# A change to a kernel

A Trainium2 kernel in raw Bass. Each change is traced through the code before it is run; then its result is given, and at the end why.

## The inputs

The reference program's inputs, by name, type and shape:

~~~text
x: float32 [16, 128, 128]
cond_1024: float32 [16, 128]
L0_cond_Wx: float32 [128, 512]
L0_cond_Wh: float32 [128, 512]
L0_cond_b: float32 [512]
L0_attn_Wq: float32 [128, 16, 64]
L0_attn_Wkv_down: float32 [128, 32]
L0_attn_Wk_up: float32 [32, 16, 64]
L0_attn_Wv_up: float32 [32, 16, 64]
L0_attn_Wout: float32 [16, 64, 128]
L0_cond2_Wz: float32 [256, 128]
L0_cond2_bz: float32 [128]
L0_cond2_Wr: float32 [256, 128]
L0_cond2_br: float32 [128]
L0_cond2_Wh: float32 [256, 128]
L0_cond2_bh: float32 [128]
L0_cond2_Wp: float32 [128, 128]
L0_cond2_bp: float32 [128]
L0_ffn_gate_w: float32 [8, 128]
L0_ffn_w1: float32 [8, 128, 512]
L0_ffn_b1: float32 [8, 512]
L0_ffn_w2: float32 [8, 512, 128]
L0_ffn_b2: float32 [8, 128]
~~~

## The kernel

This version passes the check below. Parts that the changes do not touch are left out, as marked.

~~~python
import numpy as np
import concourse.bass as bass
from concourse import mybir
from contextlib import ExitStack
B, T, D = 16, 128, 128
H, HD, LD = 16, 64, 32
E, F = 8, 512
GS = 8
TOK = GS * B
NG = T // GS
TB = 16
NBLK = T // TB
HQ = 4
HG = H // HQ
NU = B // 2
FC = F // 128
NEG = -1.0e30
SH = 256.0
SW = 256.0
SP = SH * SW
W1_STEP = (17, 18, 19, 20, 21, 22, 23, 25)
LAG = 30
LAST = T + LAG
O_S, O_T, O_V = 2, 4, 5
O_P = (10, 13)
NVIS = NBLK + 1
# ... lines 27 to 35 stand in the diff
def half_at(k):
    for h, o in enumerate(O_P):
        q, r = divmod(k - o, TB)
        if r == 0 and 1 <= q <= NBLK:
            return 2 * (q - 1) + h
    return None
def latents_at(k):
    return k // GS - 1 if k % GS == 0 and GS <= k <= T else None
def visit_of(i):
    return (i + 1) // 2, 0 if i == 0 else (i - 1) % 2
def tiles_of(m):
# ... lines 47 to 53 stand in the diff
    groups = {}
    for m in range(NVIS):
# ... lines 56 to 59 left out
        elif m == NVIS - 2:
            for e in range(E):
                groups.setdefault((up_step(m, e) + 3, "A"), []).extend((m, e, tg) for tg in range(n))
        else:
            for at, slot, (e, tg) in DOWNS:
                if tg < n:
# ... lines 66 to 71 stand in the diff
        UP_AT.setdefault(up_step(_m, _e), []).append((_m, _e))
DOWN_AT = down_groups()
ORDER = {}
for _at in sorted(DOWN_AT):
    for _d in DOWN_AT[_at]:
# ... lines 77 to 82 stand in the diff
    f32 = mybir.dt.float32
    f16 = mybir.dt.float16
# ... lines 85 to 87 left out
    AX = mybir.AxisListType
    ctx = ExitStack()
    with ctx:
        def sb(name, shape, dt=f32):
            return ctx.enter_context(nc.sbuf_tensor(name, shape, dt))
        def pb(name, shape, dt=f32):
            return ctx.enter_context(nc.psum_tensor(name, shape, dt))
        def sem(name):
            return ctx.enter_context(nc.semaphore(name))
        ident = sb("ident", [128, 128])
# ... lines 98 to 103 left out
        bias = sb("bias", [128, 2, 128])
# ... lines 105 to 127 left out
        gateW = sb("gateW", [128, E])
        tri = sb("tri", [128, E, E])
# ... lines 130 to 134 left out
        x1T = sb("x1T", [128, T * B])
# ... lines 136 to 138 left out
        g8 = sb("g8", [128, T + 2, B])
        gp = g8[:, T, :]
# ... lines 141 to 150 left out
        gB = sb("gB", [128, B])
        gC = sb("gC", [128, B])
# ... lines 153 to 164 stand in the diff
        hid = sb("hid", [128, NHID, FC, 2 * TOK])
        early = hid[0:HD, :, :, :].rearrange("p s c t -> p (s c t)")
        WqT = early[:, 0:2048].rearrange("p (h d) -> p h d", h=H)
# ... lines 168 to 185 stand in the diff
        pG = pb("pG", [128, 4, GS, B])
        pS = pb("pS", [128, 512])
        pV = pb("pV", [128, 512])
        pC = pb("pC", [128, 512])
        pH = [pb(f"pH{n}", [128, 512]) for n in range(2)]
# ... lines 191 to 203 left out
        cleared = sem("cleared")
# ... lines 205 to 241 left out
        g_prop = sem("g_prop")
        g_p = sem("g_p")
        lat_mm = sem("lat_mm")
        lat_done = sem("lat_done")
        lat_split = sem("lat_split")
        latn_done = sem("latn_done")
# ... lines 248 to 251 left out
        s_mm = sem("s_mm")
        mx_done = sem("mx_done")
# ... lines 254 to 259 stand in the diff
        ot_done = sem("ot_done")
        proj_mm = sem("proj_mm")
        x1_done = sem("x1_done")
        r_mm = sem("r_mm")
        r_copy = sem("r_copy")
        r_low = sem("r_low")
        r_th = sem("r_th")
# ... lines 267 to 273 stand in the diff
        acc_done = sem("acc_done")
        stored = [sem(f"stored{n}") for n in range(6)]
        block = ctx.enter_context(nc.Block())
        def whole(t):
# ... lines 278 to 284 stand in the diff
        V_ = pV[:, 0:256].rearrange("p (j c) -> p j c", j=4)
        def seq(t, p, h):
            return t[:, :].rearrange("p (t b) -> p t b", b=B)[:, TB * p:TB * (p + 1), 8 * h:8 * h + 8].rearrange("p t b -> p b t")
        def bank_of(slot):
# ... lines 289 to 292 left out
        def _(sp):
# ... lines 294 to 317 left out
            for m in range(NVIS - 3, NVIS):
                for tg in range(2):
                    used = slots_used(m, tg) + (tg < len(tiles_of(m)))
                    if used:
                        sp.wait_ge(stored[2 * (m % 3) + tg], 16 * used)
        @block.gpsimd
        def _(pool):
            pool.memset(whole(bias), 0.0).then_inc(cleared, 1)
            pool.memset(whole(gscale), 0.0).then_inc(cleared, 1)
            pool.memset(whole(ind32), 0.0).then_inc(cleared, 1)
            pool.memset(whole(b2), 0.0).then_inc(cleared, 1)
            pool.memset(whole(lT), 0.0).then_inc(cleared, 1)
            pool.wait_ge(loaded_i, 3 * 16)
            pool.tensor_copy(whole(ind), whole(ind32)).then_inc(set_ind, 1)
# ... lines 332 to 340 stand in the diff
                pool.memset(onesP[q:q + 1, :], 1.0).then_inc(set_ones, 1)
            pool.wait_ge(set_ones, 4)
            def split_latents(G):
                c = slice(GS * G, GS * G + GS)
                pool.wait_ge(lat_done, G + 1)
                pool.tensor_copy(lathi[:, :, c], latT[:, :, c]).then_inc(lat_split, 1)
                pool.wait_ge(lat_split, 2 * G + 1)
                pool.tensor_tensor(latlo[:, :, c], latT[:, :, c], lathi[:, :, c], ALU.subtract).then_inc(lat_split, 1)
                pool.wait_ge(lat_split, 2 * G + 2)
            def spread_queries(n):
# ... lines 351 to 353 left out
                if n == 0:
                    pool.wait_ge(cleared, NCLEAR)
                if n >= 2:
                    pool.wait_ge(s_mm, n - 1)
                for q in range(HQ):
                    r = slice(32 * q, 32 * q + 32)
                    pool.tensor_copy(qbd[r, n % 2, :, :, q, :],
# ... lines 361 to 371 stand in the diff
                    split_latents(latents_at(k))
                n = unit_at(k, O_S)
                if unit_at(k + 1, O_S) is not None and (n is None or n + 1 != unit_at(k + 1, O_S)):
# ... lines 375 to 382 stand in the diff
                return nc.tensor.matmul(o, lhsT=lhsT, rhs=rhs, start=start, stop=stop, skip_group_check=True)
            def flat(t):
                return t.rearrange("p a b -> p (a b)")
# ... lines 386 to 403 stand in the diff
                mm(pL[:, :, :, :].rearrange("p g s b -> p (g s b)"), biasP[:, 0, :], ind[:, :], start=True)
                if G == 0:
                    pe.wait_ge(set_lwx, 2)
                    pe.wait_ge(loaded_x0, 16)
                if G == 1:
                    pe.wait_ge(loaded_x, 16)
                for g in range(4):
                    mm(pL[:, g, :, :].rearrange("p s b -> p (s b)"), lWx[:, g, :], xT[:, G * TOK:(G + 1) * TOK])
            def l_step(t):
# ... lines 413 to 420 left out
                for g in range(4):
                    last = mm(pL[:, g, s, :], lWhi[:, g, :], hlo[:, t, :])
                last.then_inc(l_gates, 1)
            def lat_q(G, k):
                hi, lo = (flat(t[:, GS * G + 1:GS * G + GS + 1, :]) for t in (hhi, hlo))
                pe.wait_ge(l_lo, GS * G + GS)
                if G == 0:
# ... lines 428 to 438 stand in the diff
                mm(M, Wkvdlo[:, :], hi).then_inc(lat_mm, 1)
                before_c(k)
                for g in range(HG):
                    Y, heads = pC[:, TOK * g:TOK * (g + 1)], slice(128 * g, 128 * (g + 1))
                    mm(Y, Wqkhi[:, heads], hi, start=True)
                    mm(Y, Wqkhi[:, heads], lo)
                    last = mm(Y, Wqklo[:, heads], hi)
                last.then_inc(q_mm, 1)
            def scores(n):
                p, u = divmod(n, NU)
                L = keys(p)
# ... lines 450 to 453 left out
                if n:
                    pe.wait_ge(exp_done, 4 * n)
                mm(S_of(L)[:, :, L - TB:L], ident16[:, :], cmask[:, :, :], start=True)
                for j in range(4):
                    b = 2 * u + j // 2
                    S = S_of(L)[:, j, :]
                    mm(S, flat(qbd[:, n % 2, 0, j, :, :]), lathi[:, b, 0:L])
                    mm(S, flat(qbd[:, n % 2, 0, j, :, :]), latlo[:, b, 0:L])
                    last = mm(S, flat(qbd[:, n % 2, 1, j, :, :]), lathi[:, b, 0:L])
# ... lines 463 to 487 stand in the diff
                if hh == 0:
                    pe.wait_ge(set_vo, 1)
                before_c(k)
                for g in range(HG):
                    o = OT[:, hh % 2, :, :, :].rearrange("p u (b g) (c t) -> p u b g c t", g=2, c=2)[:, :, :, g // 2, g % 2, :]
                    last = mm(pC[:, 0:TOK], Wvo[:, g, :], o.rearrange("p u b t -> p (u b) t"), start=(g == 0))
                last.then_inc(proj_mm, 1)
            def g_fill(G):
                if G == 0:
                    pe.wait_ge(set_gru, 8)
                else:
                    pe.wait_ge(g_c, GS * G)
                pe.wait_ge(x1_done, 2 * (G // 2) + 2)
                mm(pG[:, :, :, :].rearrange("p g s b -> p (g s b)"), biasP[:, 1, :], ind[:, :], start=True)
                for g in range(3):
                    mm(pG[:, g, :, :].rearrange("p s b -> p (s b)"), gWx[:, g, :], x1T[:, G * TOK:(G + 1) * TOK])
            def g_step(t):
# ... lines 505 to 509 left out
                else:
# ... lines 511 to 515 left out
                    for g in range(2):
                        last = mm(pG[:, g, s, :], gWhi[:, g, :], glo[:, t - 1, :])
                last.then_inc(g_rz, 1)
            def g_candidate(t):
                pe.wait_ge(g_rh, t + 1)
                W = gW1 if t % 4 == 0 else gW2
                mm(pG[:, 2, t % GS, :], W[:, 2, :], gRZ[:, 0, :]).then_inc(g_cand, 1)
            def g_propagate(t):
                pe.wait_ge(g_h, t + 1)
# ... lines 525 to 538 stand in the diff
                W = len(tiles) * TOK
                pe.wait_ge(g_lo, GS * (tiles[-1] + 1))
                if n >= 2:
                    pe.wait_ge(gelu, 2 * (n - 1))
                hi, lo = (flat(t[:, GS * tiles[0]:GS * (tiles[-1] + 1), :]) for t in (ghi, glo))
                for c in range(2):
                    Y, cols = pH[cp][:, 256 * c:256 * c + W], slice(128 * (2 * cp + c), 128 * (2 * cp + c + 1))
                    mm(Y, w1hi[:, e, cols], hi, start=(c == 0))
                    mm(Y, w1hi[:, e, cols], lo)
                    last = mm(Y, w1lo[:, e, cols], hi)
                last.then_inc(up_mm, 1)
            def experts_down(k, slot):
                for at, (m, e, tg) in enumerate(DOWN_AT[(k, slot)]):
                    n = ORDER[(m, e, tg)]
                    pe.wait_ge(gelu, 4 * (E * m + e + 1))
# ... lines 554 to 556 left out
                    if at == 0:
                        before = [ORDER[d] for (j, sl), ds in DOWN_AT.items() if sl == slot and j < k for d in ds]
                        if before:
                            pe.wait_ge(acc_done, max(before) + 1)
# ... lines 561 to 568 stand in the diff
                        last = mm(Y, hid[:, e % NHID, c, TOK * tg:TOK * (tg + 1)], w2[:, e, c, :])
                    last.then_inc(down_mm, 1)
# ... lines 571 to 577 left out
            for k in range(STEPS):
                t, g = k, k - LAG
# ... lines 580 to 585 stand in the diff
                    keep_warm(k, 3)
                if half_at(k) is not None and k % TB == O_P[1]:
                    project(half_at(k), k)
                if latents_at(k) is not None and k % TB == 0:
                    lat_q(latents_at(k), k)
                if (k, "A") in DOWN_AT:
                    experts_down(k, "A")
                if 0 <= g < T:
# ... lines 594 to 614 stand in the diff
                    lat_q(latents_at(k), k)
                if half_at(k) is not None and k % TB != O_P[1]:
# ... lines 617 to 622 stand in the diff
                    pe.wait_ge(loaded_fold, 4 * 16)
                    for h in range(H):
                        last = mm(pH[0][:, LD * h:LD * (h + 1)], WqT[:, h, :], WkT[:, h, :], start=True)
                    last.then_inc(fold_qk, 1)
                if k == 2:
                    for h in range(H):
# ... lines 629 to 636 stand in the diff
                    scores(unit_at(k, O_S))
                if k < LAG:
                    keep_warm(k, 0 if k in (1, 2) else 2)
        @block.scalar
        def _(act):
            A = nc.scalar.activation
            act.dma_start(whole(h0T), a["h0T"]).then_inc(loaded_h, 16)
            act.dma_start(xT[:, 0:TOK], a["xT"][:, 0:TOK]).then_inc(loaded_x0, 16)
# ... lines 645 to 700 left out
            def q_copy(G):
                par, t0 = (G // 2) % 2, GS * (G % 2)
                act.wait_ge(q_mm, G + 1)
                if G >= 4:
                    act.wait_ge(qbd_done, HQ * NU * (G // 2 - 1))
                A(qh[:, par, 0, :, :, t0:t0 + GS], pC[:, :].rearrange("p (g s b) -> p b g s", g=HG, b=B),
                  ACT.Copy, scale=1.0 / SP).then_inc(q_hi, 1)
            def exps(n):
                L = keys(n // NU)
# ... lines 710 to 724 stand in the diff
                if n == 0:
                    act.wait_ge(loaded_moe, 4 * 16)
                if cp == 0 and E * m + e >= NHID:
                    act.wait_ge(down_mm, max(ORDER[(m - 1, e, tg)] for tg in range(len(tiles_of(m - 1)))) + 1)
                W = TOK * len(tiles_of(m))
                for c in range(2):
                    A(hid[:, e % NHID, 2 * cp + c, 0:W], pH[cp][:, 256 * c:256 * c + W], ACT.Gelu,
                      bias=b1[:, e, 2 * cp + c:2 * cp + c + 1], scale=1.0 / SP).then_inc(gelu, 1)
            for k in range(STEPS):
                t, g = k, k - LAG
                if 0 <= g < T:
                    act.wait_ge(g_rz, g + 1)
# ... lines 737 to 776 stand in the diff
            dve.wait_ge(set_bias, 2)
            V.tensor_copy(whole(biasP), whole(bias)).then_inc(set_bias, 1)
            dve.wait_ge(set_bias, 3)
            V.tensor_tensor(bias[64:128, :, :], bias[64:128, :, :], biasP[64:128, :, :], ALU.subtract).then_inc(set_bias, 1)
            dve.wait_ge(set_bias, 4)
            V.tensor_copy(biasP[64:128, :, :], bias[64:128, :, :]).then_inc(set_bias, 1)
            dve.wait_ge(set_bias, 5)
            V.tensor_tensor(bias[96:128, :, :], bias[96:128, :, :], biasP[96:128, :, :], ALU.subtract).then_inc(set_lo, 1)
# ... lines 785 to 787 left out
            for g, half in zip(GATE, HALVES):
                last = V.scalar_tensor_tensor(lWlo[:, g, :], lWh[:, g, :], half * SW, lWhi[:, g, :], ALU.mult, ALU.subtract)
            last.then_inc(set_lo, 1)
            V.scalar_tensor_tensor(hlo[:, 0, :], h0T[:, :], SH, hhi[:, 0, :], ALU.mult, ALU.subtract).then_inc(set_lo, 1)
            def setup(k):
# ... lines 793 to 810 left out
                if k - 1 in W1_STEP:
                    e = W1_STEP.index(k - 1)
                    dve.wait_ge(set_w1hi, e + 1)
                    V.scalar_tensor_tensor(w1lo[:, e, :], w1[:, e, :], SW, w1hi[:, e, :], ALU.mult, ALU.subtract).then_inc(set_w1, 1)
                if k == 4:
                    V.tensor_copy(cmask[:, :, :], mask32[:, :].unsqueeze(1).to_broadcast([128, 4, TB])).then_inc(set_mask, 1)
            def lat_copy(G):
                dve.wait_ge(lat_mm, G + 1)
                if G == 0:
# ... lines 820 to 847 stand in the diff
            def turn_values(n):
                hh, u = divmod(n, 4)
                dve.wait_ge(on_done, n + 1)
                if hh >= 2:
                    dve.wait_ge(proj_mm, hh - 1)
                V.transpose(OT[:, hh % 2, u, :, :], On[:, :, :]).then_inc(ot_done, 1)
            def add_x(hh):
                p, h = divmod(hh, 2)
                dve.wait_ge(proj_mm, hh + 1)
                if hh == 0:
                    dve.wait_ge(loaded_x, 16)
                    dve.wait_ge(loaded_x0, 16)
                V.tensor_tensor(seq(x1T, p, h), pC[:, 0:TOK].rearrange("p (b t) -> p b t", b=8), seq(xT, p, h),
# ... lines 861 to 916 stand in the diff
                    at = T if g % 4 == 0 else g - 1
                    prev, last = g8[:, at, :], T + 1
                    dve.wait_ge(g_tanh, g + 1)
                    V.scalar_tensor_tensor(gRZ[:, :, :], gT[:, :, :], 1.0, g8[:, at:last + 1:last - at, :],
                                           ALU.add, ALU.mult).then_inc(g_rh, 1)
                    V.scalar_tensor_tensor(gA[:, :], gT[:, 1, :], -1.0, prev, ALU.add, ALU.mult).then_inc(g_a, 1)
                if unit_at(k - 1, O_S) is not None:
                    maximum(unit_at(k - 1, O_S))
                if half_at(k) is not None and k % TB == O_P[1]:
                    add_x(half_at(k))
                if 0 <= g < T:
                    dve.wait_ge(g_c, g + 1)
                    V.tensor_tensor(gB[:, :], gRZ[:, 1, :], gC[:, :], ALU.mult).then_inc(g_b, 1)
                    dve.wait_ge(g_b, g + 1)
                    keep = -SH / 2 if g % 4 == 0 else -0.5
                    V.scalar_tensor_tensor(ghi[:, g, :], gA[:, :], keep, gB[:, :], ALU.mult, ALU.add).then_inc(g_hi, 1)
# ... lines 933 to 952 stand in the diff
                    V.tensor_tensor(hfull[:, :], oK[:, :], lC[:, :], ALU.mult).then_inc(l_h, 1)
# ... lines 954 to 975 stand in the diff
    import concourse.bacc as _bacc
    from concourse.bass_utils import run_bass_kernel_spmd as _run
    x = {k: np.asarray(v) for k, v in inputs.items()}
# ... lines 979 to 1020 left out
~~~

## The check

Each version is built for the chip and then run in the instruction-level simulator with its race detector on. The run must end, and the outputs must be finite and agree with the reference within bounds. A version can fail by a data race, a semaphore race, a deadlock, NaN or inf, wrong values, a read of memory that it has not written, or a refusal by the build. The simulator fills memory that was never written with NaN and refuses most reads of bytes that still belong to an earlier tile.

## Change 1, to the kernel above

~~~diff
--- before.py
+++ after.py
@@ -27,9 +27,9 @@
 WARM_END = 42
 NHID = 8
 UPS = tuple(42 + e for e in range(E))
-DOWNS = ((46, "A", (0, 0)), (47, "A", (0, 1)), (49, "A", (1, 0)), (50, "A", (1, 1)), (50, "B", (2, 0)), (50, "B", (2, 1)),
-         (51, "A", (3, 0)), (51, "B", (3, 1)), (51, "B", (4, 0)), (52, "A", (4, 1)), (52, "B", (5, 0)), (53, "B", (5, 1)),
-         (54, "B", (6, 0)), (57, "B", (6, 1)), (59, "B", (7, 0)), (60, "B", (7, 1)))
+DOWNS = ((46, "A", (0, 0)), (47, "A", (1, 0)), (48, "B", (2, 0)), (49, "A", (3, 0)), (50, "A", (4, 0)), (50, "B", (0, 1)),
+         (51, "A", (1, 1)), (51, "B", (2, 1)), (52, "A", (3, 1)), (52, "B", (4, 1)), (53, "B", (5, 0)), (54, "B", (5, 1)),
+         (55, "B", (6, 0)), (57, "B", (6, 1)), (59, "B", (7, 0)), (60, "B", (7, 1)))
 def unit_at(k, o):
     q, u = divmod(k - o, TB)
     return NU * (q - 1) + u if u < NU and 1 <= q <= NBLK else None
@@ -47,7 +47,10 @@
     return [i for i in (2 * m - 1, 2 * m) if 0 <= i < NG]
 def route_step(i):
     m, tg = visit_of(i)
-    return LAST if i == NG - 1 else TB * m + (38 if i == 2 * m else 30)
+    return LAST if i == NG - 1 else TB * m + (30 if i < 2 * m else 44 if 0 < i < NG - 2 else 38)
+def route_stages(i):
+    at = route_step(i)
+    return (at, at + 1, at + 2, at + 2, at + 2) if i >= NG - 2 else (at + 1, at + 2, at + 3, at + 4, at + 5)
 def up_step(m, e):
     return LAST + e if m == NVIS - 1 else 150 + e if m == NVIS - 2 else TB * m + UPS[e]
 def down_groups():
@@ -66,6 +69,7 @@
                     groups.setdefault((TB * m + at, slot), []).append((m, e, tg))
     return groups
 ROUTES = {route_step(i): i for i in range(NG)}
+FIRST, THS, SOFT, PICK, GATES = ({route_stages(i)[n]: i for i in range(NG)} for n in range(5))
 UP_AT = {}
 for _m in range(NVIS):
     for _e in range(E):
@@ -77,6 +81,9 @@
         ORDER[_d] = len(ORDER)
 STEP_OF = {ORDER[_d]: _at for (_at, _slot), _ds in DOWN_AT.items() for _d in _ds}
 STEPS = LAST + 3 + E
+def turned_at(k):
+    n = unit_at(k, O_T)
+    return (n, "C" if n % NU == NU - 1 else "H") if n is not None else None
 def slots_used(m, tg):
     return len([n for n in range(m) if n % 3 == m % 3 and tg < len(tiles_of(n))])
 def build(nc, a, out):
@@ -153,12 +160,14 @@
         latT = sb("latT", [128, B, T])
         lathi = sb("lathi", [128, B, T], f16)
         latlo = sb("latlo", [128, B, T], f16)
-        latN = sb("latN", [128, B, LD + 1])
+        latNhi = sb("latNhi", [128, B, LD + 1], f16)
+        latNlo = sb("latNlo", [128, B, LD + 1], f16)
         qh = sb("qh", [128, 2, 2, B, HG, TB], f16)
         qbd = sb("qbd", [128, 2, 2, 4, HQ, 32], f16)
         mx = sb("mx", [128, 4])
-        P = sb("P", [128, 3, 4, 128])
-        PTs = sb("PTs", [128, 2, 4, 128])
+        P = sb("P", [128, 2, 4, 128])
+        PThi = sb("PThi", [128, 2, 4, 128], f16)
+        PTlo = sb("PTlo", [128, 2, 4, 128], f16)
         rs = sb("rs", [128, 4])
         On = sb("On", [128, 4, LD])
         OT = sb("OT", [128, 2, 4, 4, 32])
@@ -168,18 +177,18 @@
         Wout = early[:, 2048:4096].rearrange("p (h d) -> p h d", h=H)
         WkT = early[:, 4096:4608].rearrange("p (h c) -> p h c", h=H)
         WvT = early[:, 4608:5120].rearrange("p (h c) -> p h c", h=H)
-        lg = sb("lg", [128, E])
-        lmax = sb("lmax", [128, 1])
-        low = sb("low", [128, E])
-        th = sb("th", [128, E])
+        lg = sb("lg", [128, 2, E])
+        lmax = sb("lmax", [128, 2, 1])
+        low = sb("low", [128, 2, E])
+        th = sb("th", [128, 2, E])
         spare = sb("spare", [128, 2])
-        eq = sb("eq", [128, E, E])
-        gt = sb("gt", [128, E, E])
-        rank = sb("rank", [128, E])
-        den = sb("den", [128, E])
-        ex = sb("ex", [128, E])
-        picked = sb("picked", [128, E])
-        sums = sb("sums", [128, 4])
+        eq = sb("eq", [128, 2, E, E])
+        gt = sb("gt", [128, 2, E, E])
+        rank = sb("rank", [128, 2, E])
+        den = sb("den", [128, 2, E])
+        ex = sb("ex", [128, 2, E])
+        picked = sb("picked", [128, 2, E])
+        sums = sb("sums", [128, 2, 4])
         gates = sb("gates", [128, 2, 2, E])
         acc = sb("acc", [128, 3, 2, D])
         pL = pb("pL", [128, 4, GS, B])
@@ -254,6 +263,7 @@
         exp_done = sem("exp_done")
         pt_mm = sem("pt_mm")
         pt_done = sem("pt_done")
+        pt_split = sem("pt_split")
         o_mm = sem("o_mm")
         rs_done = sem("rs_done")
         on_done = sem("on_done")
@@ -267,7 +277,7 @@
         r_cmp = sem("r_cmp")
         r_rank = sem("r_rank")
         r_ranked = sem("r_ranked")
-        route = sem("route")
+        route = [sem(f"route{n}") for n in range(2)]
         up_mm = sem("up_mm")
         gelu = sem("gelu")
         down_mm = sem("down_mm")
@@ -278,7 +288,7 @@
             return t[tuple(slice(None) for _ in t.shape)]
         GATE = (slice(0, 3), slice(3, 4))
         HALVES = (0.5, 1.0)
-        NCLEAR = 10
+        NCLEAR = 11
         PARTS = (0, 64, 96)
         def S_of(L):
             return pS[:, :].rearrange("p (j t) -> p j t", j=4)[:, :, 0:L]
@@ -332,9 +342,10 @@
             pool.memset(whole(P), 0.0).then_inc(cleared, 1)
             pool.memset(whole(qbd), 0.0).then_inc(cleared, 1)
             pool.memset(whole(latT), 0.0).then_inc(cleared, 1)
-            pool.memset(latN[:, :, LD:LD + 1], 1.0).then_inc(cleared, 1)
+            pool.memset(latNhi[:, :, LD:LD + 1], 1.0).then_inc(cleared, 1)
+            pool.memset(latNlo[:, :, LD:LD + 1], 0.0).then_inc(cleared, 1)
             pool.memset(g8[:, T + 1, :], SH / 2).then_inc(cleared, 1)
-            assert NCLEAR == 10
+            assert NCLEAR == 11
             pool.memset(whole(onesP), 0.0).then_inc(set_ones, 1)
             pool.wait_ge(set_ones, 1)
             for q in PARTS:
@@ -361,11 +372,12 @@
                                      qh[r, p % 2, :, 2 * u:2 * u + 2, :, :].rearrange("p l b (g c) t -> p l (b g) (c t)", g=2)).then_inc(qbd_done, 1)
                 pool.wait_ge(qbd_done, HQ * (n + 1))
             def rank_experts(n):
+                e, g = eq[:, n % 2, :, :], gt[:, n % 2, :, :]
                 pool.wait_ge(r_cmp, 2 * n + 1)
-                pool.tensor_tensor(eq[:, :, :], eq[:, :, :], tri[:, :, :], ALU.mult).then_inc(r_rank, 1)
+                pool.tensor_tensor(e, e, tri[:, :, :], ALU.mult).then_inc(r_rank, 1)
                 pool.wait_ge(r_cmp, 2 * n + 2)
                 pool.wait_ge(r_rank, 2 * n + 1)
-                pool.tensor_tensor(gt[:, :, :], gt[:, :, :], eq[:, :, :], ALU.add).then_inc(r_rank, 1)
+                pool.tensor_tensor(g, g, e, ALU.add).then_inc(r_rank, 1)
                 pool.wait_ge(r_rank, 2 * n + 2)
             for k in range(STEPS):
                 if latents_at(k) is not None:
@@ -375,8 +387,8 @@
                     spread_queries(unit_at(k + 1, O_S))
                 if unit_at(k + 2, O_S) is not None and unit_at(k + 1, O_S) is not None:
                     spread_queries(unit_at(k + 2, O_S))
-                if k in ROUTES:
-                    rank_experts(ROUTES[k])
+                if k in FIRST:
+                    rank_experts(FIRST[k])
         @block.tensor
         def _(pe):
             def mm(o, lhsT, rhs, start=False, stop=True):
@@ -386,18 +398,16 @@
             def keep_warm(k, n):
                 for _ in range(n):
                     mm((pY if k < 5 else pH[0])[:, :], still[:, 0:128], still[:, :], start=True)
-            def bank_c(nq, npj, nr):
+            def before_c(k):
+                nq = len([j for j in range(k) if latents_at(j) is not None])
+                npj = len([j for j in range(k) if half_at(j) is not None])
+                turned = [turned_at(j)[0] for j in range(k) if turned_at(j) is not None and turned_at(j)[1] == "C"]
                 if nq:
                     pe.wait_ge(q_lo, 4 * nq)
                 if npj:
                     pe.wait_ge(x1_done, npj)
-                if nr:
-                    pe.wait_ge(r_copy, 2 * nr)
-            def before_c(k):
-                nq = len([j for j in range(k) if latents_at(j) is not None])
-                npj = len([j for j in range(k) if half_at(j) is not None])
-                nr = len([j for j in range(k) if j in ROUTES])
-                bank_c(nq, npj, nr)
+                if turned:
+                    pe.wait_ge(pt_split, turned[-1] + 1)
             def l_fill(G):
                 if G:
                     pe.wait_ge(l_tanh, GS * G)
@@ -428,11 +438,8 @@
                     pe.wait_ge(set_kvd, 2)
                     pe.wait_ge(set_qk, 1)
                     pe.wait_ge(set_qklo, 1)
-                before = [ORDER[d] for (j, slot), ds in DOWN_AT.items() if slot == "B" and j < k for d in ds]
                 if G:
                     pe.wait_ge(lat_done, G)
-                if before:
-                    pe.wait_ge(acc_done, max(before) + 1)
                 M = pY[:, 3 * TOK:4 * TOK]
                 mm(M, Wkvdhi[:, :], hi, start=True)
                 mm(M, Wkvdhi[:, :], lo)
@@ -463,25 +470,33 @@
                 last.then_inc(s_mm, 1)
             def turn_probs(n, k):
                 pe.wait_ge(exp_done, 4 * (n + 1))
-                if n:
-                    pe.wait_ge(pt_done, n)
-                ups = len([at for at in UP_AT if at < k])
-                if ups:
-                    pe.wait_ge(gelu, 4 * ups)
+                if turned_at(k)[1] == "C":
+                    before_c(k)
+                    bank = pC
+                else:
+                    if n:
+                        pe.wait_ge(pt_split, n)
+                    ups = len([at for at in UP_AT if at < k])
+                    if ups:
+                        pe.wait_ge(gelu, 4 * ups)
+                    bank = pH[1]
                 for j in range(4):
-                    last = nc.tensor.transpose(pH[1][:, 128 * j:128 * (j + 1)], P[:, n % 3, j, :], ident[:, :])
+                    last = nc.tensor.transpose(bank[:, 128 * j:128 * (j + 1)], P[:, n % 2, j, :], ident[:, :])
                 last.then_inc(pt_mm, 1)
             def values(n, k):
                 p, u = divmod(n, NU)
-                pe.wait_ge(pt_done, n + 1)
-                pe.wait_ge(latn_done, p + 1)
+                pe.wait_ge(pt_split, n + 1)
+                pe.wait_ge(latn_done, 2 * (p + 1))
                 if n:
                     pe.wait_ge(on_done, n)
                 before = [ORDER[d] for (j, slot), ds in DOWN_AT.items() if slot == "A" and j < k for d in ds]
                 if before:
                     pe.wait_ge(acc_done, max(before) + 1)
                 for j in range(4):
-                    last = mm(V_[:, j, 0:LD + 1], PTs[:, n % 2, j, :], latN[:, 2 * u + j // 2, :], start=(j == 0))
+                    b = 2 * u + j // 2
+                    mm(V_[:, j, 0:LD + 1], PThi[:, n % 2, j, :], latNhi[:, b, :], start=(j == 0))
+                    mm(V_[:, j, 0:LD + 1], PThi[:, n % 2, j, :], latNlo[:, b, :])
+                    last = mm(V_[:, j, 0:LD + 1], PTlo[:, n % 2, j, :], latNhi[:, b, :])
                 last.then_inc(o_mm, 1)
             def project(hh, k):
                 pe.wait_ge(ot_done, 4 * (hh + 1))
@@ -525,14 +540,15 @@
                 mm(pG[:, 3, (t + 1) % GS, :], gWp[:, :], g8[:, t, :]).then_inc(g_prop, 1)
             def route_x(n, k):
                 pe.wait_ge(g_h, GS * (n + 1))
-                before_c(k)
-                mm(pC[:, 0:E], flat(g8[:, GS * n:GS * (n + 1), :]), gateW[:, :], start=True)
-                nc.tensor.transpose(pC[:, 128:256], x1T[:, n * TOK:(n + 1) * TOK], ident[:, :]).then_inc(r_mm, 1)
+                if n:
+                    pe.wait_ge(r_copy, 2 * n)
+                mm(pV[:, 256:256 + E], flat(g8[:, GS * n:GS * (n + 1), :]), gateW[:, :], start=True)
+                nc.tensor.transpose(pV[:, 384:512], x1T[:, n * TOK:(n + 1) * TOK], ident[:, :]).then_inc(r_mm, 1)
             def expert_up(m, e, cp, k):
                 n = 2 * (E * m + e) + cp
-                turned = len([j for j in range(k + 1) if unit_at(j, O_T) is not None])
+                turned = [turned_at(j)[0] for j in range(k + 1) if turned_at(j) is not None and turned_at(j)[1] == "H"]
                 if cp == 1 and turned:
-                    pe.wait_ge(pt_done, turned)
+                    pe.wait_ge(pt_split, turned[-1] + 1)
                 if n == 0:
                     pe.wait_ge(set_w1, E)
                 tiles = tiles_of(m)
@@ -561,8 +577,6 @@
                         units = len([j for j in range(k) if unit_at(j, O_V) is not None])
                         if slot == "A":
                             pe.wait_ge(on_done, units)
-                        else:
-                            pe.wait_ge(lat_done, len([j for j in range(k + 1) if latents_at(j) is not None]))
                     Y = bank_of(slot)[:, D * at:D * (at + 1)]
                     mm(Y, onesP[:, :], b2P[:, D * e:D * (e + 1)], start=(at == 0))
                     for c in range(FC):
@@ -580,6 +594,8 @@
                 prop = 0 <= g < T - 1 and g % 4 == 3
                 if 0 <= g < T:
                     g_step(g)
+                if unit_at(k, O_T) is not None:
+                    turn_probs(unit_at(k, O_T), k)
                 if unit_at(k, O_V) is not None:
                     values(unit_at(k, O_V), k)
                 elif LAG <= k < WARM_END:
@@ -594,21 +610,18 @@
                     g_candidate(g)
                 if t < T:
                     l_step(t)
-                if unit_at(k, O_T) is not None:
-                    turn_probs(unit_at(k, O_T), k)
+                if (g + 1) % GS == 0 and 0 <= g + 1 < T:
+                    g_fill((g + 1) // GS)
+                    if prop:
+                        g_propagate(g)
+                    prop = False
+                for m, e in UP_AT.get(k, []):
+                    expert_up(m, e, 0, k)
+                if prop and k in UP_AT:
+                    g_propagate(g)
+                    prop = False
                 if (k, "B") in DOWN_AT:
                     experts_down(k, "B")
-                if (g + 1) % GS == 0 and 0 <= g + 1 < T:
-                    if unit_at(k, O_T) is None:
-                        for m, e in UP_AT.get(k, []):
-                            expert_up(m, e, 0, k)
-                    g_fill((g + 1) // GS)
-                if prop and unit_at(k, O_T) is not None:
-                    g_propagate(g)
-                    prop = False
-                if not ((g + 1) % GS == 0 and 0 <= g + 1 < T and unit_at(k, O_T) is None):
-                    for m, e in UP_AT.get(k, []):
-                        expert_up(m, e, 0, k)
                 if prop:
                     g_propagate(g)
                 if latents_at(k) is not None and k % TB != 0:
@@ -617,6 +630,8 @@
                     project(half_at(k), k)
                 if k in ROUTES:
                     route_x(ROUTES[k], k)
+                if t % GS == GS - 1 and t + 1 < T:
+                    l_fill((t + 1) // GS)
                 for m, e in UP_AT.get(k, []):
                     expert_up(m, e, 1, k)
                 if k == 1:
@@ -629,8 +644,6 @@
                         q, hg = h % HQ, h // HQ
                         last = mm(pH[1][32 * q:32 * q + 32, D * hg:D * (hg + 1)], WvT[:, h, :], Wout[:, h, :], start=True)
                     last.then_inc(fold_vo, 1)
-                if t % GS == GS - 1 and t + 1 < T:
-                    l_fill((t + 1) // GS)
                 if k < WARM_END:
                     keep_warm(k, 0 if k in (1, 2) else 2)
                 if unit_at(k, O_S) is not None:
@@ -710,15 +723,16 @@
                 act.wait_ge(mx_done, n + 1)
                 if n == 0:
                     act.wait_ge(cleared, NCLEAR)
-                if n >= 3:
-                    act.wait_ge(pt_mm, n - 2)
+                if n >= 2:
+                    act.wait_ge(pt_mm, n - 1)
                 for j in range(4):
-                    A(P[:, n % 3, j, 0:L], S_of(L)[:, j, :], ACT.Exp, bias=mx[:, j:j + 1]).then_inc(exp_done, 1)
-            def pt_copy(n):
+                    A(P[:, n % 2, j, 0:L], S_of(L)[:, j, :], ACT.Exp, bias=mx[:, j:j + 1]).then_inc(exp_done, 1)
+            def pt_copy(n, k):
                 act.wait_ge(pt_mm, n + 1)
                 if n >= 2:
                     act.wait_ge(o_mm, n - 1)
-                A(PTs[:, n % 2, :, :].rearrange("p j q -> p (j q)"), pH[1][:, :], ACT.Copy).then_inc(pt_done, 1)
+                bank = pC if turned_at(k)[1] == "C" else pH[1]
+                A(PThi[:, n % 2, :, :].rearrange("p j q -> p (j q)"), bank[:, :], ACT.Copy, scale=SH).then_inc(pt_done, 1)
             def activate(m, e, cp):
                 n = 2 * (E * m + e) + cp
                 act.wait_ge(up_mm, n + 1)
@@ -737,40 +751,44 @@
                     A(gT[:, :, :], pG[:, 0:2, g % GS, :], ACT.Tanh, scale=1.0 / SP).then_inc(g_tanh, 1)
                 for m, e in UP_AT.get(k - 1, []):
                     activate(m, e, 0)
+                early = unit_at(k, O_T) is not None and k >= LAG and k - 1 not in UP_AT
+                if early:
+                    pt_copy(unit_at(k, O_T), k)
                 if 0 <= g < T:
                     act.wait_ge(g_cand, g + 1)
                     A(gC[:, :], pG[:, 2, g % GS, :], ACT.Tanh, scale=1.0 / SP).then_inc(g_c, 1)
                 if t < T:
                     act.wait_ge(l_gates, t + 1)
                     A(lT[:, 0:4, :], pL[:, :, t % GS, :], ACT.Tanh, scale=1.0 / SP).then_inc(l_tanh, 1)
+                if unit_at(k, O_T) is not None and not early:
+                    pt_copy(unit_at(k, O_T), k)
                 if unit_at(k - 1, O_S) is not None:
                     exps(unit_at(k - 1, O_S))
                 for m, e in UP_AT.get(k - 1, []):
                     activate(m, e, 1)
+                if 0 <= g < T - 1 and g % 4 == 3:
+                    act.wait_ge(g_prop, g // 4 + 1)
+                    A(gp, pG[:, 3, (g + 1) % GS, :], ACT.Tanh, scale=1.0 / SP).then_inc(g_p, 1)
                 if t < T:
                     act.wait_ge(l_c, t + 1)
                     A(lC[:, :], lT[:, 4, :], ACT.Tanh, scale=0.5).then_inc(l_tc, 1)
                 setup(k)
-                if 0 <= g < T - 1 and g % 4 == 3:
-                    act.wait_ge(g_prop, g // 4 + 1)
-                    A(gp, pG[:, 3, (g + 1) % GS, :], ACT.Tanh, scale=1.0 / SP).then_inc(g_p, 1)
-                if unit_at(k, O_T) is not None:
-                    pt_copy(unit_at(k, O_T))
                 if k % TB == O_S + NU and TB < k < T + 2 * TB:
                     A(spare[:, 0:1], still[:, 0:1], ACT.Gelu)
                 if k % TB == O_S and k <= T + O_S:
                     A(spare[:, 1:2], still[:, 0:1], ACT.Exp)
                 if latents_at(k) is not None:
                     q_copy(latents_at(k))
-                if k - 1 in ROUTES:
-                    n = ROUTES[k - 1]
+                if k in THS:
+                    n = THS[k]
                     act.wait_ge(r_low, n + 1)
-                    A(th[:, :], low[:, :], ACT.Tanh, scale=0.5).then_inc(r_th, 1)
+                    A(th[:, n % 2, :], low[:, n % 2, :], ACT.Tanh, scale=0.5).then_inc(r_th, 1)
         @block.vector
         def _(dve):
             V = nc.vector
             V.memset(whole(still), 0.0).then_inc(set_still, 1)
-            V.memset(latN[:, :, 0:LD], 0.0)
+            V.memset(latNhi[:, :, 0:LD], 0.0)
+            V.memset(latNlo[:, :, 0:LD], 0.0)
             dve.wait_ge(loaded_b, 6 * 16)
             for n in range(2):
                 V.tensor_scalar(bias[:, n, :], bias[:, n, :], gscale[:, n:n + 1], None, ALU.mult).then_inc(set_bias, 1)
@@ -820,28 +838,36 @@
                     dve.wait_ge(cleared, NCLEAR)
                 V.tensor_scalar(latT[:, :, GS * G:GS * G + GS], pY[:, 3 * TOK:4 * TOK].rearrange("p (s b) -> p b s", b=B),
                                 1.0 / SP, None, ALU.mult).then_inc(lat_done, 1)
-            def q_rest(G):
+            def q_rest(G, groups):
                 par, t0 = (G // 2) % 2, GS * (G % 2)
                 dve.wait_ge(q_hi, G + 1)
-                for g in range(HG):
+                for g in groups:
                     V.scalar_tensor_tensor(qh[:, par, 1, :, g, t0:t0 + GS],
                                            pC[:, TOK * g:TOK * (g + 1)].rearrange("p (s b) -> p b s", b=B), 1.0 / SP,
                                            qh[:, par, 0, :, g, t0:t0 + GS], ALU.mult, ALU.subtract).then_inc(q_lo, 1)
-            def turn_latents(p):
+            def turn_latents(p, whole_t, turned):
                 j = p // 2
                 rows = slice(32 * j, 32 * j + 32)
-                dve.wait_ge(lat_done, 2 * p + 2)
+                dve.wait_ge(lat_split, 2 * (2 * p + 2))
                 if p:
                     dve.wait_ge(o_mm, NU * p)
-                V.transpose(latN[rows, :, 0:LD], latT[rows, :, 32 * j:32 * j + 32]).then_inc(latn_done, 1)
+                V.transpose(turned[rows, :, 0:LD], whole_t[rows, :, 32 * j:32 * j + 32]).then_inc(latn_done, 1)
             def maximum(n):
                 dve.wait_ge(s_mm, n + 1)
                 if n:
                     dve.wait_ge(exp_done, 4 * n)
                 V.tensor_reduce(mx[:, :], S_of(keys(n // NU)), AX.X, ALU.max, negate=True).then_inc(mx_done, 1)
-            def normalise(n):
+            def pt_rest(n, k):
+                dve.wait_ge(pt_done, n + 1)
+                if n >= 2:
+                    dve.wait_ge(o_mm, n - 1)
+                bank = pC if turned_at(k)[1] == "C" else pH[1]
+                V.scalar_tensor_tensor(PTlo[:, n % 2, :, :].rearrange("p j q -> p (j q)"), bank[:, :], SH,
+                                       PThi[:, n % 2, :, :].rearrange("p j q -> p (j q)"), ALU.mult, ALU.subtract).then_inc(pt_split, 1)
+            def invert(n):
                 dve.wait_ge(o_mm, n + 1)
                 V.reciprocal(rs[:, :].unsqueeze(2), V_[:, :, LD:LD + 1]).then_inc(rs_done, 1)
+            def normalise(n):
                 dve.wait_ge(rs_done, n + 1)
                 V.tensor_tensor(On[:, :, :], V_[:, :, 0:LD], rs[:, :].unsqueeze(2).to_broadcast([128, 4, LD]),
                                 ALU.mult).then_inc(on_done, 1)
@@ -861,56 +887,72 @@
                                 ALU.add).then_inc(x1_done, 1)
             def route_first(n):
                 m, tg = visit_of(n)
+                h, at = n % 2, 10 * (n // 2)
                 dve.wait_ge(r_mm, n + 1)
-                V.tensor_copy(lg[:, :], pC[:, 0:E]).then_inc(r_copy, 1)
+                V.tensor_copy(lg[:, h, :], pV[:, 256:256 + E]).then_inc(r_copy, 1)
                 if slots_used(m, tg):
                     dve.wait_ge(stored[2 * (m % 3) + tg], 16 * slots_used(m, tg))
-                V.tensor_copy(acc[:, m % 3, tg, :], pC[:, 128:256]).then_inc(r_copy, 1)
+                V.tensor_copy(acc[:, m % 3, tg, :], pV[:, 384:512]).then_inc(r_copy, 1)
                 dve.wait_ge(r_copy, 2 * n + 1)
-                V.tensor_reduce(lmax[:, :], lg[:, :], AX.X, ALU.max).then_inc(route, 1)
-                li, lj = lg[:, :].unsqueeze(2).to_broadcast([128, E, E]), lg[:, :].unsqueeze(1).to_broadcast([128, E, E])
-                V.tensor_tensor(eq[:, :, :], lj, li, ALU.is_equal).then_inc(r_cmp, 1)
-                V.tensor_tensor(gt[:, :, :], lj, li, ALU.is_gt).then_inc(r_cmp, 1)
-                dve.wait_ge(route, 10 * n + 1)
-                V.tensor_scalar(low[:, :], lg[:, :], lmax[:, 0:1], None, ALU.subtract).then_inc(r_low, 1)
+                V.tensor_reduce(lmax[:, h, :], lg[:, h, :], AX.X, ALU.max).then_inc(route[h], 1)
+                li, lj = lg[:, h, :].unsqueeze(2).to_broadcast([128, E, E]), lg[:, h, :].unsqueeze(1).to_broadcast([128, E, E])
+                V.tensor_tensor(eq[:, h, :, :], lj, li, ALU.is_equal).then_inc(r_cmp, 1)
+                V.tensor_tensor(gt[:, h, :, :], lj, li, ALU.is_gt).then_inc(r_cmp, 1)
+                dve.wait_ge(route[h], at + 1)
+                V.tensor_scalar(low[:, h, :], lg[:, h, :], lmax[:, h, 0:1], None, ALU.subtract).then_inc(r_low, 1)
             def route_soft(n):
-                at = 10 * n
+                h, at = n % 2, 10 * (n // 2)
                 dve.wait_ge(r_th, n + 1)
-                V.tensor_scalar(den[:, :], th[:, :], -1.0, 1.0, ALU.mult, ALU.add).then_inc(route, 1)
-                dve.wait_ge(route, at + 2)
-                V.reciprocal(den[:, :], den[:, :]).then_inc(route, 1)
-                dve.wait_ge(route, at + 3)
-                V.scalar_tensor_tensor(ex[:, :], th[:, :], 1.0, den[:, :], ALU.add, ALU.mult).then_inc(route, 1)
+                V.tensor_scalar(den[:, h, :], th[:, h, :], -1.0, 1.0, ALU.mult, ALU.add).then_inc(route[h], 1)
+                dve.wait_ge(route[h], at + 2)
+                V.reciprocal(den[:, h, :], den[:, h, :]).then_inc(route[h], 1)
+                dve.wait_ge(route[h], at + 3)
+                V.scalar_tensor_tensor(ex[:, h, :], th[:, h, :], 1.0, den[:, h, :], ALU.add, ALU.mult).then_inc(route[h], 1)
             def route_pick(n):
-                at = 10 * n
-                dve.wait_ge(route, at + 4)
-                V.tensor_reduce(sums[:, 0:1], ex[:, :], AX.X, ALU.add).then_inc(route, 1)
+                h, at = n % 2, 10 * (n // 2)
+                dve.wait_ge(route[h], at + 4)
+                V.tensor_reduce(sums[:, h, 0:1], ex[:, h, :], AX.X, ALU.add).then_inc(route[h], 1)
                 dve.wait_ge(r_rank, 2 * n + 2)
-                V.tensor_reduce(rank[:, :], gt[:, :, :], AX.X, ALU.add).then_inc(r_ranked, 1)
+                V.tensor_reduce(rank[:, h, :], gt[:, h, :, :], AX.X, ALU.add).then_inc(r_ranked, 1)
                 dve.wait_ge(r_ranked, n + 1)
-                V.scalar_tensor_tensor(picked[:, :], rank[:, :], 2.0, ex[:, :], ALU.is_lt, ALU.mult).then_inc(route, 1)
-                dve.wait_ge(route, at + 6)
-                V.tensor_reduce(sums[:, 1:2], picked[:, :], AX.X, ALU.add).then_inc(route, 1)
+                V.scalar_tensor_tensor(picked[:, h, :], rank[:, h, :], 2.0, ex[:, h, :], ALU.is_lt, ALU.mult).then_inc(route[h], 1)
+                dve.wait_ge(route[h], at + 6)
+                V.tensor_reduce(sums[:, h, 1:2], picked[:, h, :], AX.X, ALU.add).then_inc(route[h], 1)
             def route_gates(n):
                 m, tg = visit_of(n)
-                at = 10 * n
-                dve.wait_ge(route, at + 7)
-                V.scalar_tensor_tensor(sums[:, 2:3], sums[:, 0:1], 1.0e-9, sums[:, 1:2], ALU.mult, ALU.add).then_inc(route, 1)
-                dve.wait_ge(route, at + 8)
-                V.reciprocal(sums[:, 3:4], sums[:, 2:3]).then_inc(route, 1)
-                dve.wait_ge(route, at + 9)
-                V.tensor_scalar(gates[:, m % 2, tg, :], picked[:, :], sums[:, 3:4], None, ALU.mult).then_inc(route, 1)
+                h, at = n % 2, 10 * (n // 2)
+                dve.wait_ge(route[h], at + 7)
+                V.scalar_tensor_tensor(sums[:, h, 2:3], sums[:, h, 0:1], 1.0e-9, sums[:, h, 1:2], ALU.mult, ALU.add).then_inc(route[h], 1)
+                dve.wait_ge(route[h], at + 8)
+                V.reciprocal(sums[:, h, 3:4], sums[:, h, 2:3]).then_inc(route[h], 1)
+                dve.wait_ge(route[h], at + 9)
+                V.tensor_scalar(gates[:, m % 2, tg, :], picked[:, h, :], sums[:, h, 3:4], None, ALU.mult).then_inc(route[h], 1)
             def combine(k, slot):
                 dve.wait_ge(down_mm, ORDER[DOWN_AT[(k, slot)][-1]] + 1)
                 for at, (m, e, tg) in enumerate(DOWN_AT[(k, slot)]):
                     if e == 0:
                         i = tiles_of(m)[tg]
-                        dve.wait_ge(route, 10 * (i + 1))
+                        dve.wait_ge(route[i % 2], 10 * (i // 2 + 1))
                         dve.wait_ge(r_copy, 2 * (i + 1))
                     else:
                         dve.wait_ge(acc_done, ORDER[(m, e - 1, tg)] + 1)
                     V.scalar_tensor_tensor(acc[:, m % 3, tg, :], bank_of(slot)[:, D * at:D * (at + 1)], gates[:, m % 2, tg, e:e + 1],
                                            acc[:, m % 3, tg, :], ALU.mult, ALU.add).then_inc(acc_done, 1)
+            def between(k):
+                if unit_at(k, O_T) is not None:
+                    pt_rest(unit_at(k, O_T), k)
+                if unit_at(k, O_V) is not None:
+                    normalise(unit_at(k, O_V))
+                    turn_values(unit_at(k, O_V))
+                if (k, "A") in DOWN_AT:
+                    combine(k, "A")
+                for stage, part in ((FIRST, route_first), (SOFT, route_soft), (PICK, route_pick), (GATES, route_gates)):
+                    if k in stage and stage[k] < NG - 2:
+                        part(stage[k])
+                if TB < k <= T + O_S + 1 and k % TB == O_S:
+                    turn_latents(k // TB - 1, lathi, latNhi)
+                if TB < k <= T + O_S + 1 and k % TB == O_S + 1:
+                    turn_latents(k // TB - 1, latlo, latNlo)
             for k in range(STEPS):
                 t, g = k, k - LAG
                 if 0 <= g < T:
@@ -933,20 +975,21 @@
                     V.scalar_tensor_tensor(g8[:, g, :], gA[:, :], keep, gB[:, :], ALU.mult, ALU.add).then_inc(g_h, 1)
                     dve.wait_ge(g_h, g + 1)
                     V.tensor_tensor(glo[:, g, :], g8[:, g, :], ghi[:, g, :], ALU.subtract).then_inc(g_lo, 1)
-                if unit_at(k, O_V) is not None:
-                    normalise(unit_at(k, O_V))
-                if latents_at(k - 1) is not None:
-                    q_rest(latents_at(k - 1))
                 if t < T:
                     dve.wait_ge(l_tanh, t + 1)
                     V.scalar_tensor_tensor(lP[:, :, :], lT[:, 0:2, :], 1.0, lT[:, 3:5, :], ALU.add, ALU.mult).then_inc(l_mul, 1)
                     V.tensor_scalar(oK[:, :], lT[:, 2, :], SH / 2, SH / 2, ALU.mult, ALU.add)
+                if unit_at(k, O_V) is not None:
+                    invert(unit_at(k, O_V))
+                if t < T:
                     dve.wait_ge(l_mul, t + 1)
                     V.scalar_tensor_tensor(lT[:, 4, :], lP[:, 1, :], 0.5, lP[:, 0, :], ALU.mult, ALU.add).then_inc(l_c, 1)
-                if (k, "A") in DOWN_AT:
-                    combine(k, "A")
-                if unit_at(k, O_V) is not None:
-                    turn_values(unit_at(k, O_V))
+                if k >= LAG:
+                    between(k)
+                if latents_at(k - 1) is not None:
+                    q_rest(latents_at(k - 1), range(HG) if k % TB == 1 else range(0, HG // 2))
+                if latents_at(k - 2) is not None and k % TB != 2:
+                    q_rest(latents_at(k - 2), range(HG // 2, HG))
                 if t < T:
                     dve.wait_ge(l_tc, t + 1)
                     V.tensor_tensor(hhi[:, t + 1, :], oK[:, :], lC[:, :], ALU.mult).then_inc(l_hi, 1)
@@ -954,22 +997,15 @@
                     dve.wait_ge(l_h, t + 1)
                     V.tensor_tensor(hlo[:, t + 1, :], hfull[:, :], hhi[:, t + 1, :], ALU.subtract).then_inc(l_lo, 1)
                 setup(k)
+                if k < LAG:
+                    between(k)
                 if half_at(k) is not None and k % TB != O_P[1]:
                     add_x(half_at(k))
                 if latents_at(k) is not None:
                     lat_copy(latents_at(k))
-                if k % TB == 1 and TB < k <= T + 1:
-                    turn_latents(k // TB - 1)
-                if k in ROUTES:
-                    route_first(ROUTES[k])
-                if k - 2 in ROUTES:
-                    route_soft(ROUTES[k - 2])
-                for n, part in ((ROUTES.get(k - 3), route_pick), (ROUTES.get(k - 4), route_gates)):
-                    if n is not None and n < NG - 2:
-                        part(n)
-                if ROUTES.get(k - 2, 0) >= NG - 2:
-                    route_pick(ROUTES[k - 2])
-                    route_gates(ROUTES[k - 2])
+                for stage, part in ((FIRST, route_first), (SOFT, route_soft), (PICK, route_pick), (GATES, route_gates)):
+                    if k in stage and stage[k] >= NG - 2:
+                        part(stage[k])
                 if (k, "B") in DOWN_AT:
                     combine(k, "B")
 def kernel(**inputs):
~~~

### Trace

1. Hunks in order.
 - DOWNS is reordered, and `(48, "B", (2, 0))` and a `55` step are new.
 - `route_step` moves even middle tiles to `+44`. `route_stages` and FIRST/THS/SOFT/PICK/GATES are new, and so is `turned_at`.
 - Buffers: `latN` becomes f16 `latNhi`/`latNlo`, `PTs` becomes `PThi`/`PTlo`, and `P` goes from 3 slots to 2. The routing tiles double.
 - Semaphores: `pt_split` is added and `route` becomes a pair. NCLEAR is 11.
 - Pool: memsets of the two ones/zeros columns, and `rank_experts` by slot.
 - PE: `before_c` waits on `pt_split`. `lat_q` loses its `acc_done` wait and `experts_down` slot B its `lat_done` wait. `turn_probs` may use pC, `values` uses three products, `route_x` moves to pV, and the step is reordered.
 - ACT: P slots, the scaled `pt_copy`, and `th` by slot.
 - DVE: memsets of latNhi/latNlo, `q_rest` split over steps, `turn_latents` from `lathi`/`latlo`, `pt_rest`, `invert`, routing by slot, `between`.

2. DOWNS: all 16 pairs (e, tg) appear once. For tg 0 the experts come at 46, 47, 48, 49, 50, 53, 55, 59. For tg 1 they come at 50, 51, 51, 52, 52, 54, 57, 60. Expert order per tile is kept, so `acc_done` for e-1 is issued earlier. Up for e=2 is at 44 and its down at 48, so gelu is ready.

3. NCLEAR: bias, gscale, ind32, b2, lT, P, qbd, latT, latNhi, latNlo and g8 make 11. The count agrees, and the list contains neither `lathi` nor `latlo`.

4. P slots: `exps(n)` writes slot n%2 after `pt_mm >= n-1`, so unit n-2 has been transposed. Unit 2 waits for 1, which unit 0 supplies. `PThi` slot n%2 waits `o_mm >= n-1`, and `pt_rest` waits the same plus `pt_done`. These close.

5. Transposes: unit 7 is turned at k=27 (27%16 = 11) into pC. The half at k=26 is projected before it, and its `add_x` is in DVE step 26, which does not wait on the turn. `project` at 29 waits `pt_split >= 8`, issued in DVE `between(27)`. For bank H, `expert_up` waits on the latest H unit. No cycle appears.

6. `q_rest`: G=0 (k=8) gives two groups at step 9 and two at step 10, since 10%16 is not 2. G=1 (k=16) gives all four at 17, and at 18 the guard `k % TB != 2` skips. The total is 4 per G, matching `q_lo >= 4*nq`.

7. `turn_latents`: does each byte that it now reads have a writer? At k=18 the call is `turn_latents(0, lathi, latNhi)`, with j=0 and rows 0:32. It waits `lat_split >= 4`, so G=0 and G=1 have been split. It then reads `whole_t[rows, :, 32 * j:32 * j + 32]`, that is `lathi[0:32, :, 0:32]`.
 - `split_latents(G)` writes `c = slice(GS * G, GS * G + GS)`. G=0 gives columns 0:8 and G=1 gives 8:16. G=2 is issued at k=24. Columns 16:32 of `lathi` therefore have no writer yet.
 - The previous source was `latT`, whose later columns were zero by `pool.memset(whole(latT), 0.0)`. The new sources are allocated as `sb("lathi", ...)` and `sb("latlo", ...)`, and no printed line clears them.
 - Left-out stretches could hold a memset, but none is printed and the diff adds none.

8. Do those columns matter? The transpose puts token column c on partition c, so partitions 16:32 of `latNhi[:, :, 0:32]` receive the NaN fill. The earlier `V.memset(latNhi[:, :, 0:LD], 0.0)` is overwritten there. At k=19 the call with `latlo` does the same to `latNlo`.

9. Do the zero probabilities protect? `values(0)` runs at k=21 and waits `latn_done >= 2`, so after both transposes. It computes `mm(V_[:, j, 0:LD + 1], PThi[...], latNhi[:, b, :])` over all 128 partitions. For p=0, L is presumably 16 and P beyond it is the memset zero. Zero times NaN is NaN, so columns 0:32 of V_ become NaN in every query row. `normalise`, `OT`, `project` and `x1T` carry it to the outputs. The ones column stays finite.

10. Middle and last trips: at p=1 (k=34) all of columns 0:32 exist and the rows are repaired, but p=0 has already been consumed. At p=2 (k=50) columns 48:64 were never written, so the fault recurs for each even p through 6. For p=7 (k=130) everything is written, since G=15 comes at 128.

11. The f16 transpose has input and output of the same type, SBUF to SBUF, in 32x32 blocks, so no operand rule is broken. The later `split_latents(2)` write waits `lat_done >= 3`, issued on DVE after step 19's transposes, so that overlap is ordered.

12. pV sharing: `route_x` now writes columns 256:264 and 384:512. At k=60, PE runs `values` (60%16 = 12), then `route_x(2, 60)`, which waits only `g_h >= 24` and `r_copy >= 4`. DVE's `invert` and `normalise` of that unit read pV columns 0:256. Nothing printed orders the two. The bytes are disjoint but the bank and quadrants are the same, and the Trainium skill's PSUM page says that such a PE write against a DVE read collides. This is a possible second fault, if timing or the detector exposes it.

13. pY sharing: at k=64, `lat_q` writes columns 384:512, then `experts_down(64, "B")` (m=1) follows. The removed `else` wait on `lat_done` had ordered it with `lat_copy`. `bank_of` is left out, but the removed waits point to pY. The exposure is the same as in step 12. `lat_q` at k%16 = 8 follows `g_candidate`, whose `g_rh` wait comes after `combine(k-1, "B")` on DVE, so that side is ordered.

14. Routing: `route[h]` gains 10 per tile (1 in first, 3 in soft, 3 in pick, 3 in gates), which matches `10 * (i // 2 + 1)`. Slot reuse is two tiles apart, with the gates stage at k+5 at the latest, so the counts hold.

15. Weighing: the NaN in steps 7 to 10 is on every schedule and is met at k=18, spreading at k=21. The bank overlaps are met from about k=46 and depend on how banks are tracked. The unwritten bytes are not another tile's; they are NaN-filled memory entering arithmetic. The forecast is that NaN turns up on the way, with a bank race as the next candidate.

Verdict before the run: it produces NaN or inf (chance of passing: 7 in 100).

### Result

The version read memory that it had not written, or went out of bounds.

~~~text
RuntimeError: Attempt to read data for sbuf tensor lathi (id: 62) accessed memory that's partially uninitialized
~~~

## Trying a fix

Step 7 found this: the message names `lathi`, whose columns 16:32 are unwritten when `turn_latents(0, lathi, latNhi)` reads 0:32. The repair must clear `lathi`, and `latlo`, read alike one step later, before the first split. Pool clears join `cleared`, so `NCLEAR` orders them before `lat_copy(0)`.

~~~diff
--- before.py
+++ after.py
@@ -289,5 +289,5 @@
         GATE = (slice(0, 3), slice(3, 4))
         HALVES = (0.5, 1.0)
-        NCLEAR = 11
+        NCLEAR = 13
         PARTS = (0, 64, 96)
         def S_of(L):
@@ -346,5 +346,7 @@
             pool.memset(latNlo[:, :, LD:LD + 1], 0.0).then_inc(cleared, 1)
             pool.memset(g8[:, T + 1, :], SH / 2).then_inc(cleared, 1)
-            assert NCLEAR == 11
+            pool.memset(whole(lathi), 0.0).then_inc(cleared, 1)
+            pool.memset(whole(latlo), 0.0).then_inc(cleared, 1)
+            assert NCLEAR == 13
             pool.memset(whole(onesP), 0.0).then_inc(set_ones, 1)
             pool.wait_ge(set_ones, 1)
~~~

The block transposes now find zeros in the columns no split has reached, so the zero probabilities meet zeros. Thirteen printed increments of `cleared` match the new `NCLEAR`, and `split_latents(0)` follows the clears through `lat_done`. No space is added. The remaining risk is a fault hidden so far: the shared banks `pV` and likely `pY`, where the change removed waits or added writers. That keeps the chance moderate. Chance of passing: 60 in 100.

The patched version failed with a data race.

~~~text
PsumBankConflict: PSUM bank conflict (core 0): DVE READ(pV) and the earlier PE WRITE(pV) both use PSUM bank 3, partitions 0-31, and nothing orders them: the earlier instruction is PE instruction #1145 and engine DVE is only synchronized with PE instructions through #1143. Two engines may not access one 2048-byte PSUM bank within the same 32-partition quadrant at the same time, reads included and whether or not their bytes overlap (here partitions 0-127 on PE and 0-127 on DVE): the bank is one single-ported RAM per partition and the hardware does not arbitrate. On trn2 the NEFF runs to completion and NRT reports TRAINIUM_NC_ERROR_TYPE_PSUM_COLLISION (NRT_EXEC_COMPLETED_WITH_ERR, code 1004), a colliding read can return corrupted data and a colliding Activation or DVE write is mostly dropped; measured for every pairing of a PE write, an Activation read or write and a DVE read or write in one block, clean across quadrants and across banks. Order the two with a semaphore wait, or put them on different banks. (neuron-cc's scheduler fences such pairs, in a pass concourse does not run; Tile 
~~~

### A second try, on top of the first

The first fault is gone, and one that it hid shows, foreseen in step 12. `DVE READ(pV)` meets PE write #1145, the transpose of likely `route_x(0, 38)`, while DVE has seen PE through #1143, likely the end of `l_step(38)`. `invert` and `normalise` of step 38 read `pV` then. The move of `route_x` to `pV` set it off. It needs `on_done` through its own step and `acc_done` of slot A, as at step 46. Conversely, `route_first` reads after `normalise` or `combine`, so `values` and slot A must wait for `r_copy` of earlier `FIRST` steps; waiting for the same step would deadlock. Step 13's twin: `lat_copy(48)` against `experts_down(48, "B")`, likely both `pY`, so the removed `lat_done` wait returns. The message is cut.

~~~diff
--- before.py
+++ after.py
@@ -490,4 +490,7 @@
                 pe.wait_ge(pt_split, n + 1)
                 pe.wait_ge(latn_done, 2 * (p + 1))
+                routed = len([j for j in FIRST if j < k])
+                if routed:
+                    pe.wait_ge(r_copy, 2 * routed)
                 if n:
                     pe.wait_ge(on_done, n)
@@ -545,4 +548,10 @@
                 if n:
                     pe.wait_ge(r_copy, 2 * n)
+                units = len([j for j in range(k + 1) if unit_at(j, O_V) is not None])
+                if units:
+                    pe.wait_ge(on_done, units)
+                before = [ORDER[d] for (j, slot), ds in DOWN_AT.items() if slot == "A" and j <= k for d in ds]
+                if before:
+                    pe.wait_ge(acc_done, max(before) + 1)
                 mm(pV[:, 256:256 + E], flat(g8[:, GS * n:GS * (n + 1), :]), gateW[:, :], start=True)
                 nc.tensor.transpose(pV[:, 384:512], x1T[:, n * TOK:(n + 1) * TOK], ident[:, :]).then_inc(r_mm, 1)
@@ -580,4 +589,9 @@
                         if slot == "A":
                             pe.wait_ge(on_done, units)
+                            routed = len([j for j in FIRST if j < k])
+                            if routed:
+                                pe.wait_ge(r_copy, 2 * routed)
+                        else:
+                            pe.wait_ge(lat_done, len([j for j in range(k + 1) if latents_at(j) is not None]))
                     Y = bank_of(slot)[:, D * at:D * (at + 1)]
                     mm(Y, onesP[:, :], b2P[:, D * e:D * (e + 1)], start=(at == 0))
~~~

Every PE write into `pV` now follows the DVE reads issued before it, and slot B follows `lat_copy`. The new waits name increments whose inputs PE issues earlier: `normalise` and `combine` of step 38 or 46 need nothing after `route_x`, and `lat_copy(48)` needs nothing after `lat_q` and `l_step`. The risks are a cycle through left-out lines and a further conflict in `pC`, `pH` or `pG`; the printed waits for those banks appear to close, which favours a pass. Chance of passing: 72 in 100.

The patched version passed the check.

The pass confirms the patch as a whole, though it was not run on a chip. It cures both faults: every element of `lathi` and `latlo` has a value, and the `pV` accesses are ordered. It gives up overlap of `route_x` with `normalise` and slot A's `combine`, and one removed wait. No run tested the slot B `lat_done` hunk alone; it guesses at the left-out `bank_of`. `pool.memset(whole(latT), 0.0)` now looks needless.

## Why change 1 failed

Two rules decide the case.

A DVE block transpose's read of bytes that no instruction has written is refused by the simulator; this comes from the first message. Before the change, `pool.memset(whole(latT), 0.0)` protected the columns that the block transpose reads ahead of their latents. On a chip the bytes are whatever lay there. They meet probabilities that should be zero past L (`keys` is left out), so finite leftovers likely vanish, while an Inf or NaN pattern would spoil the values. Which occurs is not run.

Two engines may not touch one PSUM bank within a quadrant unordered, even at disjoint bytes; the second message states it and the Trainium skill's PSUM page agrees. Before the change the routing results lay in `pC`, guarded by `before_c` through `q_lo`, `x1_done` and `r_copy`, so `pV` needed order only between `values`, likely slot A, and their readers. The move left the new pairs without a wait. For slot B the wait on `lat_done` kept `experts_down` behind `lat_copy`, if `bank_of` gives `pY` as is likely.

The trace in hindsight. Step 7 decided the first fault and holds; the verdict missed the kind of failure.

Step 15 is false in "NaN-filled memory entering arithmetic": the simulator refused the read itself, so steps 8 and 9 were never reached. It is also false in "from about k=46": `route_step(0)` is 38, where `values` and `route_x(0, 38)` already share `pV`. Once the read was mended, a DVE read of `pV` at that step against the PE write was reported, so step 12 named a real second fault but met it too late, at k=60.

Step 7 allowed for a left-out memset; the result settles that none covered all of `lathi`. Step 9's L "presumably 16" and step 13's bank for slot B rest on left-out lines. No run reported the overlap of step 13, and the patched version mends it together with `pV`, so its need is not shown by a run. By the printed schedule it would begin at k=48, with `(48, "B", (2, 0))`.

To carry over. When a block read is moved to a different source buffer, compare the columns it reads at each call with those written by then, and check that any zero fill protecting the old buffer moved with the read. Where the simulator tracks unwritten bytes, expect most reads of them, a DVE block transpose's among them, to be refused before any NaN spreads. When a result is moved to another PSUM bank, list that bank's other writers and readers and order each new pair in both directions, from the first step at which both are active.
